# A change to a kernel

A Trainium2 kernel in raw Bass. Each change is traced through the code before it is run; then its result is given, and at the end why.

## The inputs

The reference program's inputs, by name, type and shape:

~~~text
x: float32 [8, 256, 512]
ctx_2048: float32 [8, 256, 512]
L0_xattn_Wh: float32 [4, 128, 128]
L0_xattn_wg_w: float32 [512, 512]
L0_xattn_wo_w: float32 [512, 512]
L0_xattn_gn_gamma: float32 [512]
L0_xattn_gn_beta: float32 [512]
L0_ffn_w1: float32 [1408, 512]
L0_ffn_w2: float32 [512, 1408]
L0_ffn_w3: float32 [1408, 512]
L1_xattn_Wi: float32 [1536, 16]
L1_xattn_bi: float32 [16]
L1_xattn_Wf: float32 [1536, 16]
L1_xattn_bf: float32 [16]
L1_xattn_ln_scale: float32 [512]
L1_ffn_norm_w: float32 [512]
L1_ffn_gate_w: float32 [32, 512]
L1_ffn_w13: float32 [32, 512, 512]
L1_ffn_w2: float32 [32, 256, 512]
L1_ffn_shared_gate_w: float32 [512, 256]
L1_ffn_shared_up_w: float32 [512, 256]
L1_ffn_shared_down_w: float32 [256, 512]
~~~

## The kernel

This version passes the check below. Parts that the changes do not touch are left out, as marked.

~~~python
from contextlib import ExitStack, contextmanager
import numpy as np
import concourse.bass as bass
from concourse import mybir
ALU = mybir.AluOpType
ACT = mybir.ActivationFunctionType
AX = mybir.AxisListType
F32 = mybir.dt.float32
BF16 = mybir.dt.bfloat16
I32 = mybir.dt.int32
U32 = mybir.dt.uint32
ds = bass.ds
P = 128
B, S, D = 8, 256, 512
KD = D // P
CB = S // P
T = B * S
NT = T // P
# ... lines 19 to 32 left out
NE, TOPK, FI = 32, 4, 256
CAP = 2 * T * TOPK // NE
RT = CAP // P
KI = FI // P
ROUTES = NE * RT
class Steps:
    def __init__(self, eng, sem):
        self.eng, self.sem, self.n, self.base = eng, sem, 0, 0
    def did(self, ins):
        ins.then_inc(self.sem, 1)
        self.n += 1
    def settle(self):
        self.eng.wait_ge(self.sem, self.base + self.n)
    def then(self, ins):
        self.did(ins)
        self.settle()
    @contextmanager
    def loop(self, lo, hi, per):
        before = self.n
        with self.eng.Fori(lo, hi) as i:
            self.base, self.n = (i - lo) * per + before, 0
            yield i
            assert self.n == per, f"{self.sem}: {self.n} steps in a round"
        self.base, self.n = 0, before + (hi - lo) * per
def shape_constants():
# ... lines 58 to 67 left out
    ident = np.eye(P, dtype=np.float32)
    future = np.where(r[:, None] <= r[None, :], 0.0, MASKED).astype(np.float32)
    before = (r[:, None] < r[None, :]).astype(np.float32)
# ... lines 71 to 76 left out
def program(nc, a, out, upto=99):
    with ExitStack() as top:
        held = [ExitStack(), []]
        def sem(name):
            held[1].append(held[0].enter_context(nc.semaphore(name)))
            return held[1][-1]
# ... lines 83 to 85 left out
                def _(pool):
                    nums = sorted(s.num for s in held[1])
                    runs = [n for n in nums if n - 1 not in nums]
                    for lo in runs:
                        hi = next(n for n in range(lo, 257) if n not in nums)
                        pool.sem_clear(range(lo, hi))
            held[0].close()
            held[:] = [ExitStack(), []]
        def scratch_dram(name, shape, dt=F32):
            return nc.dram_tensor(name, shape, dt, kind="Internal").ap()
        def psum(st, name, shape, dt=F32):
            return st.enter_context(nc.psum_tensor(name, shape, dt))
        def sbuf(st, name, shape, dt=F32):
            return st.enter_context(nc.sbuf_tensor(name, shape, dt))
        x = sbuf(top, "x_res", [P, NT, D])
        ident = sbuf(top, "ident", [P, P])
        powers = sbuf(top, "powers", [P, 2])
        x_rows = a["x"].rearrange("b (c p) d -> p (b c) d", p=P)
        ctx_rows = a["ctx_2048"].rearrange("b (c p) d -> p (b c) d", p=P)
        with ExitStack() as st:
            tern = {n: sbuf(st, f"tern_{n}", [P, KF * D], BF16) for n in ("w1", "w3", "w2")}
            w_mean = sbuf(st, "w_mean", [P, 3])
            raw = sbuf(st, "raw", [P, KF * D])
            with ExitStack() as sr:
                retention(nc, sr, sem, sbuf, psum, a, x, x_rows, ctx_rows, ident, powers, tern, w_mean, raw, upto)
            if upto >= 2:
                bit_ffn(nc, st, sem, sbuf, psum, x, ident, powers, tern, w_mean)
        clear_semaphores()
        if upto >= 3:
            with ExitStack() as st:
                mlstm(nc, st, sem, sbuf, psum, scratch_dram, a, x, ctx_rows, ident, powers, upto)
        if upto >= 4:
            with ExitStack() as st:
                experts(nc, st, sem, sbuf, psum, scratch_dram, a, x, ident, powers, out)
        else:
            dumped = sem("dumped")
            with nc.Block() as block:
                @block.sync
                def _(sp):
                    sp.dma_start(out.rearrange("b (c p) d -> p (b c) d", p=P), x[:]).then_inc(dumped, 16)
                    sp.wait_ge(dumped, 16)
        held[0].close()
class Norm:
# ... lines 129 to 136 left out
    def stats(self, steps, sources, eps):
# ... lines 138 to 144 left out
        self.nc.vector.tensor_scalar(self.ve[:, 0:len(sources)], self.mv[:, 0:len(sources), 1], eps, None,
                                     ALU.add).then_inc(self.var_ready, 1)
    def power(self, pool, powers, n, lanes):
        pool.wait_ge(self.var_ready, n)
        self.nc.gpsimd.tensor_tensor(self.rstd[:, 0:lanes], self.ve[:, 0:lanes],
                                     powers[:, 0:1].to_broadcast([P, lanes]), ALU.pow).then_inc(self.rstd_ready, 1)
def retention(nc, st, sem, sbuf, psum, a, x, x_rows, ctx_rows, ident, powers, tern, w_mean, raw, upto):
# ... lines 152 to 162 left out
    def load_raw(eng, j):
        src = a[f"L0_ffn_{names[j]}"].rearrange("(j p) d -> p j d", p=P)
        eng.dma_start(raw[:].rearrange("p (j d) -> p j d", j=src.shape[1]), src).then_inc(raw_in, 16)
    def abs_sum(act, j):
        act.wait_ge(raw_in, 16 * (j + 1))
        nc.scalar.activation(tern[names[j]][:], raw[:], ACT.Abs, accum_out=rsum[:, j:j + 1]).then_inc(abs_done, 1)
# ... lines 169 to 177 left out
    with ExitStack() as sa:
# ... lines 179 to 187 left out
        xt = sbuf(sa, "xt", [P, KD, S])
# ... lines 189 to 195 left out
        fill_done, dve_step = sem("fill_done"), sem("r_dve_step")
        setup_ps, setup_sb = sem("setup_ps"), sem("setup_sb")
        xn_ready, xt_ps, ct_ps, xt_sb, ct_sb = (sem(n) for n in ("xn_ready", "xt_ps", "ct_ps", "xt_sb", "ct_sb"))
        q_ps, v_ps, w_ps, q_sb, v_sb, w_sb = (sem(n) for n in ("q_ps", "v_ps", "w_ps", "q_sb", "v_sb", "w_sb"))
        scored, a_ready, ctx_used = sem("scored"), sem("a_ready"), sem("ctx_used")
        block = sa.enter_context(nc.Block())
        @block.sync
        def _(sp):
            sp.dma_start(x[:, 0:CB, :], x_rows[:, 0:CB, :]).then_inc(x_in[0], 16)
            sp.dma_start(ident[:], a["consts"][:, C_ID:C_ID + P]).then_inc(ident_in, 16)
# ... lines 206 to 220 left out
        def _(pool):
            steps = Steps(pool, pool_step)
            nc.gpsimd.memset(zeros[:], 0.0).then_inc(fill_done, 1)
            nc.gpsimd.memset(powers[:, 0:1], -0.5).then_inc(fill_done, 1)
            nc.gpsimd.memset(powers[:, 1:2], -1.0).then_inc(fill_done, 1)
            nc.gpsimd.memset(ones[:], 1.0).then_inc(fill_done, 1)
            pool.wait_ge(fill_done, 4)
            norm.power(pool, powers, 1, CB)
            with pool.Fori(0, B - 1) as b:
                norm.power(pool, powers, b + 2, CB)
            ternary(pool, steps, 0)
# ... lines 232 to 289 left out
        def _(pe):
# ... lines 291 to 304 left out
            def turn(dst, src, done):
                for k in range(KD):
                    last = nc.tensor.transpose(dst[:, k * P:(k + 1) * P], src[:, k * P:(k + 1) * P], ident[:])
                last.then_inc(done, 1)
# ... lines 309 to 354 left out
    with ExitStack() as sb_:
# ... lines 356 to 364 left out
        wo_in, dve_step = sem("wo_in"), sem("gn_dve_step")
        o_ps, y_ready, y_ps, y_scaled, z_ready, p_ps, x_added = (
            sem(n) for n in ("o_ps", "y_ready", "y_ps", "y_scaled", "z_ready", "p_ps", "x_added"))
        block = sb_.enter_context(nc.Block())
        @block.sync
        def _(sp):
            sp.dma_start(wo[:], a["L0_xattn_wo_w"].rearrange("(k p) n -> p k n", p=P)).then_inc(wo_in, 16)
            sp.dma_start(gam[:], a["L0_xattn_gn_gamma"].rearrange("(k p) -> p k", p=P),
                         allow_slow_non_contiguous=True).then_inc(wo_in, 16)
            sp.dma_start(bet[:], a["L0_xattn_gn_beta"].rearrange("(k p) -> p k", p=P),
                         allow_slow_non_contiguous=True).then_inc(wo_in, 16)
            load_raw(sp, 1)
            sp.wait_ge(pool_step, 2 * ROUND_STEPS)
            load_raw(sp, 2)
        @block.gpsimd
        def _(pool):
            steps = Steps(pool, pool_step)
            steps.n = ROUND_STEPS
            norm.power(pool, powers, 1, CB)
            norm.power(pool, powers, 2, CB)
            ternary(pool, steps, 1)
            with pool.Fori(2, B) as b:
                norm.power(pool, powers, b + 1, CB)
            ternary(pool, steps, 2)
# ... lines 389 to 441 left out
        def _(dve):
            steps = Steps(dve, dve_step)
            def normalise(b):
# ... lines 445 to 447 left out
                for c in range(CB):
                    nc.vector.tensor_scalar(y[:, c, :], o_bank[c][:], norm.mv[:, c, 0:1], norm.rstd[:, c:c + 1],
                                            ALU.subtract, ALU.mult).then_inc(y_ready, 1)
            def gate(b):
                for c in range(CB):
                    dve.wait_ge(y_scaled, 2 * b + c + 1)
                    z = zt[:, c, :].rearrange("p (k n) -> p k n", n=P)
                    nc.vector.tensor_tensor(z, z, wt[:, :, ds(S * b + c * P, P)], ALU.mult).then_inc(z_ready, 1)
            def residual(b):
                for c in range(CB):
                    dve.wait_ge(p_ps, 2 * b + c + 1)
                    nc.vector.tensor_tensor(x[:, ds(CB * b + c, 1), :], x[:, ds(CB * b + c, 1), :], p_bank[c][:],
                                            ALU.add).then_inc(x_added, 1)
            normalise(0)
            with steps.loop(0, B - 1, 4) as b:
                gate(b)
                normalise(b + 1)
                residual(b)
            gate(B - 1)
            residual(B - 1)
def bit_ffn(nc, st, sem, sbuf, psum, x, ident, powers, tern, w_mean):
    w1t = sbuf(st, "w1t", [P, KD, F0], BF16)
    w3t = sbuf(st, "w3t", [P, KD, F0], BF16)
    w2t = sbuf(st, "w2t", [P, KF, D], BF16)
    identb = sbuf(st, "identb", [P, P], BF16)
    xn = sbuf(st, "f_xn", [P, D])
    big = sbuf(st, "f_big", [P, 1])
    deq = sbuf(st, "f_deq", [P, 2])
# ... lines 476 to 494 left out
    dve_step, act_step = sem("f_dve_step"), sem("f_act_step")
# ... lines 496 to 502 left out
    for src, dst in (("w1", w1t), ("w3", w3t)):
        for k in range(KD):
            for j0 in range(0, KF, KA):
                n = min(KA, KF - j0)
                jobs.append(([tern[src][:, (j0 + j) * D + k * P:(j0 + j) * D + (k + 1) * P] for j in range(n)],
                             dst[:, k, j0 * P:(j0 + n) * P].rearrange("p (j n) -> p j n", n=P)))
    for f0 in range(0, KF, 2):
        n = min(2, KF - f0)
        jobs.append(([tern["w2"][:, m * F0 + (f0 + j) * P:m * F0 + (f0 + j + 1) * P] for j in range(n) for m in range(KD)],
                     w2t[:, f0:f0 + n, :].rearrange("p f (m n) -> p (f m) n", n=P)))
    block = st.enter_context(nc.Block())
    @block.gpsimd
    def _(pool):
        norm.power(pool, powers, 1, 1)
        with pool.Fori(1, NT) as t:
            norm.power(pool, powers, t + 1, 1)
    @block.tensor
    def _(pe):
        pe.wait_ge(idb_ready, 1)
        for n, (pieces, _) in enumerate(jobs):
# ... lines 523 to 534 left out
        def up(t, first=False):
            pe.wait_ge(xqt_sb, t + 1)
            for bank, wgt, done, freed in ((g_bank, w1t, g_ps, sil_ready), (u_bank, w3t, u_ps, u_used)):
                if not first:
                    pe.wait_ge(freed, t)
                for n in range(3):
                    lo, hi = 512 * n, min(512 * n + 512, F0)
                    for k in range(KD):
                        last = nc.tensor.matmul(bank[:, n, 0:hi - lo], xqt[:, k, :], wgt[:, k, lo:hi],
                                                start=k == 0, stop=k == KD - 1)
                last.then_inc(done, 1)
        def down(t):
            pe.wait_ge(hq_ready, t + 1)
            for k in range(KF):
                last = nc.tensor.transpose(tab[:, k, :] if k < KA else tbb[:, k - KA, :], hq[:, k * P:(k + 1) * P], identb[:])
                if k == KA - 1:
                    last.then_inc(hta_ps, 1)
            last.then_inc(htb_ps, 1)
            pe.wait_ge(hta_sb, t + 1)
            pe.wait_ge(htb_sb, t + 1)
            for k in range(KF):
                last = nc.tensor.matmul(ta[:], hqt[:, k, :], w2t[:, k, :], start=k == 0, stop=k == KF - 1)
            last.then_inc(o_ps, 1)
        turn_x(0)
        up(0, first=True)
# ... lines 560 to 573 left out
    def _(act):
        for n, (pieces, dst) in enumerate(jobs):
            if n % 2:
                act.wait_ge(wt_ps, n + 1)
                nc.scalar.copy(dst, (tab, tbb)[n % 2][:, 0:len(pieces), :]).then_inc(wt_sb[n % 2], 1)
        def copy_x(t):
            act.wait_ge(xqt_ps, t + 1)
            nc.scalar.copy(xqt[:], tbb[:, 0:KD, :]).then_inc(xqt_sb, 1)
# ... lines 582 to 587 left out
        def copy_h(t):
            act.wait_ge(hta_ps, t + 1)
            nc.scalar.copy(hqt[:, 0:KA, :], tab[:, 0:KA, :]).then_inc(hta_sb, 1)
            act.wait_ge(htb_ps, t + 1)
            nc.scalar.copy(hqt[:, KA:KF, :], tbb[:, 0:KF - KA, :]).then_inc(htb_sb, 1)
# ... lines 593 to 605 left out
    def _(dve):
        steps = Steps(dve, dve_step)
        nc.vector.tensor_copy(identb[:], ident[:]).then_inc(idb_ready, 1)
# ... lines 609 to 660 left out
def mlstm(nc, st, sem, sbuf, psum, scratch_dram, a, x, ctx_rows, ident, powers, upto):
# ... lines 662 to 669 left out
    with ExitStack() as sa:
# ... lines 671 to 681 left out
        stored = [sem(f"m_stored{u}") for u in range(2)]
        dve_step, xn_ready, xt_ps, ct_ps, xt_sb, ct_sb, g_ps, g_sb = (
            sem("m_" + n) for n in ("dve_step", "xn_ready", "xt_ps", "ct_ps", "xt_sb", "ct_sb", "g_ps", "g_sb"))
        block = sa.enter_context(nc.Block())
        @block.sync
        def _(sp):
# ... lines 688 to 695 left out
            def store(b, u):
                sp.wait_ge(xt_sb, 2 * b + 2)
                sp.dma_start(qt_d[ds(b, 1)].rearrange("b p n -> p (b n)"),
                             qt[:, u].rearrange("p k n -> p (k n)")).then_inc(stored[u], 16)
                sp.wait_ge(ct_sb, 2 * b + 2)
                sp.dma_start(kt_d[ds(b, 1)].rearrange("b p n -> p (b n)"),
                             kt[:, u].rearrange("p k n -> p (k n)")).then_inc(stored[u], 16)
                sp.wait_ge(g_sb, b + 1)
                for k in range(2):
                    sp.dma_start(gate_d[k, ds(b, 1)].rearrange("b h s -> (b h) s"),
                                 gts[k * NH:(k + 1) * NH, u, :]).then_inc(stored[u], 16)
# ... lines 707 to 716 left out
        def _(pool):
            with pool.Fori(0, B) as b:
                norm.power(pool, powers, b + 1, CB)
# ... lines 720 to 800 left out
    with ExitStack() as sg:
# ... lines 802 to 804 left out
        i_in, soft_ready, fl_in, dve_step, act_step, g_ready, fl_ready, t_ps, t_sb, negm_ready, negm_out = (
            sem("d_" + n) for n in ("i_in", "soft_ready", "fl_in", "dve_step", "act_step", "g_ready", "fl_ready",
                                    "t_ps", "t_sb", "negm_ready", "negm_out"))
        block = sg.enter_context(nc.Block())
        @block.sync
        def _(sp):
            sp.dma_start(fg[:], gate_d[1].rearrange("b h s -> (b h) s")).then_inc(i_in, 16)
            sp.dma_start(ig[:], gate_d[0].rearrange("b h s -> (b h) s")).then_inc(i_in, 16)
            sp.wait_ge(negm_ready, 1)
            sp.dma_start(negm_d, negm[:]).then_inc(negm_out, 16)
            sp.wait_ge(negm_out, 16)
        @block.scalar
        def _(act):
            steps = Steps(act, act_step)
            act.wait_ge(i_in, 32)
            steps.then(nc.scalar.activation(soft[:], fg[:], ACT.Abs))
            steps.then(nc.scalar.activation(soft[:], soft[:], ACT.Exp, scale=-1.0))
            nc.scalar.activation(soft[:], soft[:], ACT.Ln, bias=1.0).then_inc(soft_ready, 1)
            act.wait_ge(fl_in, 1)
            nc.scalar.activation(fl[:], fl[:], ACT.Exp, scale=-1.0).then_inc(fl_ready, 1)
# ... lines 825 to 840 left out
        def _(pe):
            for n, (src, ready) in enumerate(((g, g_ready), (fl, fl_ready))):
                pe.wait_ge(ready, 1)
                for c in range(CB):
                    last = nc.tensor.transpose(tg[:, (2 * n + c) * P:(2 * n + c + 1) * P], src[:, c * P:(c + 1) * P], ident[:])
                last.then_inc(t_ps, 1)
    GR = 2 * NG
    with ExitStack() as sh:
# ... lines 849 to 867 left out
        cst_in = sem("h_cst_in")
# ... lines 869 to 874 left out
        block = sh.enter_context(nc.Block())
# ... lines 876 to 901 left out
        def _(pool):
# ... lines 903 to 930 left out
            pool.sem_inc(x_added, OPEN_X)
# ... lines 932 to 938 left out
        def _(act):
# ... lines 940 to 948 left out
            def take(i, k):
# ... lines 950 to 953 left out
                nc.scalar.copy(hr[:, u, :, HG * g4:HG * (g4 + 1), :], pvb[par][:]).then_inc(h_sb, 1)
# ... lines 955 to 957 left out
            act.sem_inc(d_ready, OPEN_D)
            act.sem_inc(h_sb, OPEN_H)
# ... lines 960 to 971 left out
        def _(pe):
# ... lines 973 to 992 left out
            pe.sem_inc(pv_ps, OPEN_PV)
# ... lines 994 to 1002 left out
        def _(dve):
            steps = Steps(dve, dve_step)
            dve.wait_ge(cst_in, 32)
            def weigh(i, k):
# ... lines 1007 to 1010 left out
                nc.vector.scalar_tensor_tensor(cm[:, par], qk[:, :, 0:3 * P], float(DH) ** -0.5,
                                               dm[:, par].rearrange("p j c n -> p j (c n)"),
                                               ALU.mult, ALU.mult).then_inc(c_ready, 1)
            def divide(b, u, i):
# ... lines 1015 to 1020 left out
                nc.vector.tensor_tensor(hb[:], hr[:, u, :, :, 0:DH], nrm[:].unsqueeze(3).to_broadcast([P, CB, NH, DH]),
                                        ALU.mult).then_inc(h_read, 1)
                dve.wait_ge(h_read, OPEN_R + b + 1)
                steps.then(nc.vector.tensor_reduce(mu[:], hb[:], AX.X, ALU.add))
                nc.vector.tensor_scalar(mu[:], mu[:], 1.0 / DH, None, ALU.mult).then_inc(hc_in, 1)
            def variance(b):
                dve.wait_ge(sq_ready, b + 1)
                steps.then(nc.vector.tensor_reduce(var[:], sq[:], AX.X, ALU.add))
                nc.vector.tensor_scalar(var[:], var[:], 1.0 / DH, M_EPS, ALU.mult, ALU.add).then_inc(var_ready, 1)
            dve.sem_inc(c_ready, OPEN_C)
            dve.sem_inc(h_read, OPEN_R)
            with steps.loop(0, B // 2, 12) as i:
                for k in range(GR):
                    weigh(i, k)
                    if k == NG + 1:
                        divide(2 * i, 0, i)
                    if k == NG + 3:
                        variance(2 * i)
                divide(2 * i + 1, 1, i)
                variance(2 * i + 1)
def experts(nc, st, sem, sbuf, psum, scratch_dram, a, x, ident, powers, out):
    r_d = scratch_dram("r_d", [T, D])
    eo_d = scratch_dram("eo_d", [NE * CAP, D])
    logits = sbuf(st, "logits", [P, NT, NE])
# ... lines 1045 to 1050 stand in the diff
    w13_in = [sem(f"w13_in{u}") for u in range(2)]
    w2_in = [sem(f"w2_in{u}") for u in range(2)]
    def load_w13(eng, e, u):
        eng.dma_start(w13[:, u], a["L1_ffn_w13"][ds(e, 1)].rearrange("e (k p) f -> p (e k) f", p=P)).then_inc(w13_in[u], 16)
    def load_w2(eng, e, u):
        eng.dma_start(w2[:, u], a["L1_ffn_w2"][ds(e, 1)].rearrange("e (k p) f -> p (e k) f", p=P)).then_inc(w2_in[u], 16)
    with ExitStack() as sa:
        nw = sbuf(sa, "norm_w", [P, D])
        gw = sbuf(sa, "gate_w", [NE, D])
        gwt = sbuf(sa, "gate_wt", [P, KD, NE])
        sg = sbuf(sa, "sh_gate", [P, KD, FI])
# ... lines 1062 to 1071 left out
        av = sbuf(sa, "e_av", [P, KI, S])
# ... lines 1073 to 1078 left out
        (e_in, w_in, gwt_ps, gwt_sb, dve_step, xl_ready, base_ready, ms_ready, me_ready, rr_ready, r_ready, r_free,
         r_ps, rt_sb, l_ps, l_sb, g_ps, u_ps, sil_ready, av_ready, d_ps, added) = (
            sem("e_" + n) for n in ("in", "w_in", "gwt_ps", "gwt_sb", "dve_step", "xl_ready", "base_ready", "ms_ready",
# ... lines 1082 to 1085 left out
        block = sa.enter_context(nc.Block())
        @block.sync
        def _(sp):
# ... lines 1089 to 1097 left out
            sp.sem_inc(r_free, OPEN)
            with sp.Fori(0, B // 2) as i:
                for u in range(2):
                    b = 2 * i + u
                    sp.wait_ge(r_ready, b + 1)
                    sp.dma_start(r_d[ds(S * b, S), :].rearrange("(c p) d -> p c d", p=P), r[:, u]).then_inc(r_out[u], 16)
                    sp.wait_ge(r_out[u], 16 * i + 16)
                    sp.sem_inc(r_free, 1)
        @block.gpsimd
        def _(pool):
            pool.sem_inc(base_ready, OPEN)
            with pool.Fori(0, B) as b:
                norm.power(pool, powers, b + 1, CB)
                pool.wait_ge(me_ready, b + 1)
                nc.gpsimd.tensor_tensor(rr[:], me[:], powers[:, 0:1].to_broadcast([P, CB]), ALU.pow).then_inc(rr_ready, 1)
                pool.wait_ge(xl_ready, b + 1)
                xb = x[:, ds(CB * b, CB), :]
                nc.gpsimd.tensor_tensor(xb, xb, xl[:], ALU.add).then_inc(base_ready, 1)
        @block.vector
        def _(dve):
            steps = Steps(dve, dve_step)
            dve.sem_inc(av_ready, OPEN)
            dve.wait_ge(gwt_ps, 1)
            nc.vector.tensor_copy(gwt[:], lbank[:, 0:KD * NE].rearrange("p (k n) -> p k n", n=NE)).then_inc(gwt_sb, 1)
            dve.wait_ge(e_in, 32)
            def prepare(b, u):
# ... lines 1124 to 1131 left out
                nc.vector.tensor_scalar(me[:], ms[:], 1.0 / D, M_EPS, ALU.mult, ALU.add).then_inc(me_ready, 1)
# ... lines 1133 to 1138 left out
            def finish(b):
                dve.wait_ge(l_ps, b + 1)
                nc.vector.tensor_copy(logits[:, ds(CB * b, CB), :],
                                      lbank[:, 0:CB * NE].rearrange("p (c n) -> p c n", n=NE)).then_inc(l_sb, 1)
# ... lines 1143 to 1145 left out
                nc.vector.tensor_tensor(av[:], gsil[:], ubank[:], ALU.mult).then_inc(av_ready, 1)
# ... lines 1147 to 1153 left out
            dve.sem_inc(added, 1)
            dve.sem_inc(l_sb, 1)
# ... lines 1156 to 1163 left out
        def _(act):
# ... lines 1165 to 1169 left out
            def silu(b):
# ... lines 1171 to 1175 left out
                act.wait_ge(av_ready, OPEN + b)
                nc.scalar.activation(gsil[:], gbank[:], ACT.Silu).then_inc(sil_ready, 1)
# ... lines 1178 to 1183 left out
        def _(pe):
# ... lines 1185 to 1188 left out
            pe.sem_inc(r_ps, OPEN)
            pe.sem_inc(d_ps, OPEN)
            pe.wait_ge(gwt_sb, 1)
            pe.wait_ge(w_in, 48)
            def batch(b, u):
# ... lines 1194 to 1211 left out
                pe.wait_ge(av_ready, OPEN + b + 1)
# ... lines 1213 to 1221 left out
    with ExitStack() as sr:
# ... lines 1223 to 1234 left out
        offs = sbuf(sr, "rt_offs", [P, NT, NE])
        pos = sbuf(sr, "rt_pos", [P, NT, NE])
        prod = sbuf(sr, "rt_prod", [P, TOPK, NT, NE])
        pk = sbuf(sr, "rt_pk", [P, NT, TOPK])
        pi = sbuf(sr, "rt_pi", [P, NT, TOPK], I32)
        li = sbuf(sr, "rt_li", [P, NT, TOPK], I32)
        bi = sbuf(sr, "rt_bi", [P, NT, TOPK], I32)
        lo = sbuf(sr, "rt_lo", [P, NT * TOPK])
        hi = sbuf(sr, "rt_hi", [P, NT * TOPK])
        inb = sbuf(sr, "rt_inb", [P, NT * TOPK])
        sf = sbuf(sr, "rt_sf", [P, NT * TOPK])
        ohlo = sbuf(sr, "rt_ohlo", [P, 2, TOPK, P])
        ohhi = sbuf(sr, "rt_ohhi", [P, 2, TOPK, P])
# ... lines 1248 to 1257 stand in the diff
        def _(sp):
            sp.dma_start(cst[:], a["consts"][:, C_BEF:C_ALL]).then_inc(cst_in, 16)
        @block.gpsimd
        def _(pool):
            nc.gpsimd.memset(onesb[:], 1.0).then_inc(fills, 1)
            nc.gpsimd.memset(zerob[:], 0.0).then_inc(fills, 1)
        @block.scalar
        def _(act):
            act.wait_ge(ex_in, 1)
            nc.scalar.activation(ex[:], ex[:], ACT.Exp).then_inc(ex_ready, 1)
        @block.tensor
        def _(pe):
            pe.sem_inc(hot_used, 2)
            pe.wait_ge(fills, 2)
            nc.tensor.matmul(tab[:], zerob[:], zerob[:], start=True, stop=False, skip_group_check=True)
# ... lines 1273 to 1278 stand in the diff
                    for k in range(TOPK):
                        last = nc.tensor.matmul(tab[:], ohlo[:, u, k, :], ohhi[:, u, k, :], start=False, stop=False,
                                                skip_group_check=True)
                    last.then_inc(hot_used, 1)
        @block.vector
        def _(dve):
            steps = Steps(dve, dve_step)
            dve.wait_ge(cst_in, 16)
            nc.vector.tensor_copy(beforeb[:], bef).then_inc(mask_ready, 1)
            for t in range(NT):
                steps.did(nc.vector.max(m8[:, t, :], logits[:, t, :]))
# ... lines 1290 to 1292 left out
            nc.vector.tensor_tensor(ex[:], m8[:, :, 0:TOPK], m8[:, :, 0:1].to_broadcast([P, NT, TOPK]),
                                    ALU.subtract).then_inc(ex_in, 1)
            steps.settle()
            steps.then(nc.vector.tensor_copy(ef[:], i8[:, :, 0:TOPK]))
            for k in range(TOPK):
                steps.did(nc.vector.tensor_tensor(oh[:, k], iota[:, 0:NE].unsqueeze(1).to_broadcast([P, NT, NE]),
                                                  ef[:, :, k:k + 1].to_broadcast([P, NT, NE]), ALU.is_equal))
            steps.settle()
            steps.then(nc.vector.tensor_tensor(mask[:], oh[:, 0], oh[:, 1], ALU.add))
            steps.then(nc.vector.tensor_tensor(mask[:], mask[:], oh[:, 2], ALU.add))
            nc.vector.tensor_tensor(maskb[:].rearrange("p (t n) -> p t n", n=NE), mask[:], oh[:, 3], ALU.add).then_inc(mask_ready, 1)
            steps.then(nc.vector.memset(offs[:, 0, :], 0.0))
            dve.wait_ge(ex_ready, 1)
            steps.then(nc.vector.tensor_reduce(es[:], ex[:], AX.X, ALU.add))
            steps.then(nc.vector.reciprocal(es[:], es[:]))
            steps.did(nc.vector.tensor_tensor(wk[:], ex[:], es[:].unsqueeze(2).to_broadcast([P, NT, TOPK]), ALU.mult))
# ... lines 1309 to 1314 stand in the diff
            steps.settle()
            for k in range(TOPK):
                steps.did(nc.vector.tensor_reduce(pk[:, :, k], prod[:, k], AX.X, ALU.add))
            steps.settle()
            flat = lambda v: v[:].rearrange("p t k -> p (t k)")
            steps.did(nc.vector.tensor_copy(pi[:], pk[:]))
            steps.did(nc.vector.tensor_scalar(sf[:], flat(pk), float(CAP - 1), None, ALU.min))
            steps.then(nc.vector.tensor_scalar(inb[:], flat(pk), float(CAP), None, ALU.is_lt))
            steps.did(nc.vector.tensor_scalar(li[:], pi[:], P - 1, None, ALU.bitwise_and))
            steps.then(nc.vector.tensor_scalar(bi[:], pi[:], P.bit_length() - 1, None, ALU.arith_shift_right))
# ... lines 1325 to 1327 left out
            steps.then(nc.vector.scalar_tensor_tensor(hi[:], flat(ef), float(RT), hi[:], ALU.mult, ALU.add))
            steps.then(nc.vector.scalar_tensor_tensor(hi[:], hi[:], 1.0, inb[:], ALU.add, ALU.mult))
            steps.then(nc.vector.tensor_scalar(hi[:], hi[:], -1.0, None, ALU.add))
            with dve.Fori(0, NT // 2) as i:
                for u in range(2):
                    t = 2 * i + u
                    dve.wait_ge(hot_used, t + 1)
                    for k in range(TOPK):
                        c = ds(TOPK * t + k, 1)
                        nc.vector.tensor_scalar(ohlo[:, u, k, :], iota, lo[:, c], None, ALU.is_equal)
# ... lines 1338 to 1499 stand in the diff
        y = sbuf(sc, "c_y", [P, 2, D])
        got = [sem(f"c_got{u}") for u in range(2)]
        y_out = [sem(f"c_out{u}") for u in range(2)]
        sx_ready, dve_step, y_ready, y_free = (sem("c_" + n) for n in ("sx_ready", "dve_step", "y_ready", "y_free"))
        out_rows = out.rearrange("b (c p) d -> p (b c) d", p=P)
        block = sc.enter_context(nc.Block())
        @block.gpsimd
        def _(pool):
            with pool.Fori(0, NT // 2) as i:
                for u in range(2):
                    t = 2 * i + u
                    pool.wait_ge(y_ready, t + 1)
                    nc.gpsimd.tensor_copy(sx[u][:], slot[:, ds(TOPK * t, TOPK)]).then_inc(sx_ready, 1)
                    pool.wait_ge(sx_ready, t + 1)
                    nc.gpsimd.tensor_tensor(carry[:, u:u + 1], powers[:, 0:1], powers[:, 0:1], ALU.mult)
                    for k in range(TOPK):
                        nc.gpsimd.indirect_dma_start(
                            out=rows[u][:, k, :], out_offset=None, in_=eo_d,
                            in_offset=bass.IndirectOffsetOnAxis(ap=sx[u][:, k:k + 1], axis=0),
                            bounds_check=NE * CAP - 1, oob_is_err=False).then_inc(got[u], 16)
        @block.vector
        def _(dve):
            steps = Steps(dve, dve_step)
            dve.sem_inc(y_ready, 2)
            with steps.loop(0, NT // 2, 2 * (TOPK - 1)) as i:
                for u in range(2):
                    t = 2 * i + u
                    dve.wait_ge(got[u], 16 * TOPK * (i + 1))
                    dve.wait_ge(y_free, t + 1)
                    for k in range(TOPK):
                        ins = nc.vector.scalar_tensor_tensor(
# ... lines 1531 to 1537 left out
        def _(sp):
            sp.sem_inc(y_free, 2)
            with sp.Fori(0, NT // 2) as i:
                for u in range(2):
                    t = 2 * i + u
                    sp.wait_ge(y_ready, 2 + t + 1)
                    sp.dma_start(out_rows[:, ds(t, 1), :].rearrange("p o d -> p (o d)"), y[:, u]).then_inc(y_out[u], 16)
                    sp.wait_ge(y_out[u], 16 * i + 16)
                    sp.sem_inc(y_free, 1)
# ... lines 1547 to 1562 left out
~~~

## The check

Each version is built for the chip and then run in the instruction-level simulator with its race detector on. The run must end, and the outputs must be finite and agree with the reference within bounds. A version can fail by a data race, a semaphore race, a deadlock, NaN or inf, wrong values, a read of memory that it has not written, or a refusal by the build. The simulator fills memory that was never written with NaN and refuses most reads of bytes that still belong to an earlier tile.

## Change 1, to the kernel above

~~~diff
--- before.py
+++ after.py
@@ -1045,6 +1045,9 @@
     route = sbuf(st, "route", [P, ROUTES], I32)
     slot = sbuf(st, "slot", [P, NT * TOPK], I32)
     wk = sbuf(st, "wk", [P, NT, TOPK])
+    unit_tile = sbuf(st, "unit_tile", [P, ROUTES + 2], I32)
+    unit_ends = sbuf(st, "unit_ends", [P, NE], I32)
+    rounds = sbuf(st, "rounds", [P, 1], I32)
     carry = sbuf(st, "carry", [P, 2])
     w13 = sbuf(st, "w13", [P, 2, KD, 2 * FI])
     w2 = sbuf(st, "w2", [P, 2, KI, D])
@@ -1248,10 +1251,19 @@
         rank_bank = psum(sr, "rt_rank", [P, 512])
         cnt_bank = psum(sr, "rt_cnt", [P, 512])
         tab = psum(sr, "rt_tab", [P, P])
+        tile_bank = psum(sr, "rt_tile", [P, P])
+        tiles = sbuf(sr, "rt_tiles", [P, NE])
+        tiles_i = sbuf(sr, "rt_tiles_i", [P, NE], I32)
+        ends = sbuf(sr, "rt_ends", [P, NE])
+        past = sbuf(sr, "rt_past", [P, NE])
+        unit = sbuf(sr, "rt_unit", [P, 1])
+        utile = sbuf(sr, "rt_utile", [P, 1])
+        utile_w = sbuf(sr, "rt_utile_w", [P, P])
+        fill = sbuf(sr, "rt_fill", [P, 2])
         bef, iota, tok = cst[:, 0:P], cst[:, P:2 * P], cst[:, 2 * P:2 * P + NT]
-        cst_in, dve_step, step2, ex_in, ex_ready, mask_ready, ranked, hot_ready, hot_used, tab_ps = (
+        cst_in, dve_step, step2, ex_in, ex_ready, mask_ready, ranked, hot_ready, hot_used, tile_ps = (
             sem("rt_" + n) for n in ("cst_in", "dve_step", "step2", "ex_in", "ex_ready", "mask_ready", "ranked",
-                                     "hot_ready", "hot_used", "tab_ps"))
+                                     "hot_ready", "hot_used", "tile_ps"))
         fills = sem("rt_fills")
         block = sr.enter_context(nc.Block())
         @block.sync
@@ -1273,6 +1285,8 @@
             pe.wait_ge(mask_ready, 2)
             nc.tensor.matmul(rank_bank[:], beforeb[:], maskb[:], start=True, stop=True)
             nc.tensor.matmul(cnt_bank[:], onesb[:], maskb[:], start=True, stop=True).then_inc(ranked, 1)
+            pe.wait_ge(mask_ready, 3)
+            nc.tensor.matmul(tile_bank[:], utile_w[:], ident[:], start=True, stop=True).then_inc(tile_ps, 1)
             with pe.Fori(0, NT // 2) as i:
                 for u in range(2):
                     pe.wait_ge(hot_ready, 2 * i + u + 1)
@@ -1309,6 +1323,23 @@
             dve.wait_ge(ranked, 1)
             for t in range(NT - 1):
                 steps.then(nc.vector.tensor_tensor(offs[:, t + 1, :], offs[:, t, :], cnt_bank[:, t * NE:(t + 1) * NE], ALU.add))
+            steps.then(nc.vector.tensor_tensor(tiles[:], offs[:, NT - 1, :], cnt_bank[:, (NT - 1) * NE:NT * NE], ALU.add))
+            steps.then(nc.vector.tensor_scalar(tiles[:], tiles[:], float(CAP), float(P - 1), ALU.min, ALU.add))
+            steps.then(nc.vector.tensor_copy(tiles_i[:], tiles[:]))
+            steps.then(nc.vector.tensor_scalar(tiles_i[:], tiles_i[:], P.bit_length() - 1, None, ALU.arith_shift_right))
+            steps.then(nc.vector.tensor_copy(tiles[:], tiles_i[:]))
+            steps.did(nc.vector.tensor_scalar(unit[:], tok[:, 0:1], float(T), None, ALU.add))
+            steps.then(nc.vector.tensor_tensor_scan(ends[:], tiles[:], offs[:, 0, :], 0.0, ALU.add, ALU.add))
+            steps.did(nc.vector.tensor_copy(unit_ends[:], ends[:]))
+            steps.did(nc.vector.tensor_scalar(past[:], ends[:], unit[:], None, ALU.is_le))
+            steps.then(nc.vector.tensor_scalar(tiles[:], tiles[:], -1.0, float(RT), ALU.mult, ALU.add))
+            steps.did(nc.vector.tensor_scalar(rounds[:], unit_ends[:, NE - 1:NE], 1, None, ALU.add))
+            steps.then(nc.vector.tensor_tensor(past[:], past[:], tiles[:], ALU.mult))
+            steps.did(nc.vector.tensor_scalar(rounds[:], rounds[:], 1, None, ALU.arith_shift_right))
+            steps.then(nc.vector.tensor_reduce(utile[:], past[:], AX.X, ALU.add))
+            steps.then(nc.vector.tensor_scalar(utile[:], utile[:], unit[:], float(ROUTES - 1), ALU.add, ALU.min))
+            nc.vector.tensor_copy(utile_w[:], utile[:].to_broadcast([P, P])).then_inc(mask_ready, 1)
+            steps.did(nc.vector.memset(fill[:], float(ROUTES - 1)))
             steps.then(nc.vector.tensor_tensor(pos[:], offs[:], rank_bank[:].rearrange("p (t n) -> p t n", n=NE), ALU.add))
             for k in range(TOPK):
                 steps.did(nc.vector.tensor_tensor(prod[:, k], oh[:, k], pos[:], ALU.mult))
@@ -1338,162 +1369,138 @@
                         last = nc.vector.tensor_scalar(ohhi[:, u, k, :], iota, hi[:, c], tok[:, ds(t, 1)],
                                                        ALU.is_equal, ALU.mult)
                     last.then_inc(hot_ready, 1)
+            dve.wait_ge(tile_ps, 1)
+            steps.did(nc.vector.tensor_copy(unit_tile[:, 0:ROUTES], tile_bank[:]))
+            steps.did(nc.vector.tensor_copy(unit_tile[:, ROUTES:], fill[:]))
             dve.wait_ge(hot_used, 2 + NT)
             steps.then(nc.vector.tensor_scalar(route[:], tab[:], float(T), None, ALU.add))
     with ExitStack() as se:
-        ix = [sbuf(se, f"x_ix{u}", [P, RT], I32) for u in range(2)]
-        xg = [sbuf(se, f"x_g{u}", [P, RT, D]) for u in range(2)]
-        xt = sbuf(se, "x_t", [P, KD, CAP])
-        gs = sbuf(se, "x_gs", [P, KI, CAP])
-        av = sbuf(se, "x_av", [P, KI, CAP])
-        eo = sbuf(se, "x_eo", [P, 2, RT, D])
-        abank = [psum(se, f"x_a{j}", [P, CAP]) for j in range(4)]
-        bbank = [psum(se, f"x_b{j}", [P, CAP]) for j in range(4)]
-        got = [sem(f"x_got{u}") for u in range(2)]
-        eo_out = [sem(f"x_out{u}") for u in range(2)]
-        (fills, ix_ready, xt_ps, xt_a, xt_d, gu_ps, gs_ready, av_ready, eo_ps, eo_a, eo_d_, eo_free) = (
-            sem("x_" + n) for n in ("fills", "ix_ready", "xt_ps", "xt_a", "xt_d", "gu_ps", "gs_ready", "av_ready",
-                                    "eo_ps", "eo_a", "eo_d", "eo_free"))
-        O2, O4, O8 = 2, 4, 8
+        ix = [sbuf(se, f"x_ix{s}", [P, 1], I32) for s in range(2)]
+        xg = [sbuf(se, f"x_g{s}", [P, D]) for s in range(2)]
+        xt = [sbuf(se, f"x_t{s}", [P, KD, P]) for s in range(2)]
+        gs = [sbuf(se, f"x_gs{s}", [P, FI]) for s in range(2)]
+        av = [sbuf(se, f"x_av{s}", [P, FI]) for s in range(2)]
+        avt = [sbuf(se, f"x_avt{s}", [P, KI, P]) for s in range(2)]
+        eo = [sbuf(se, f"x_eo{s}", [P, D]) for s in range(2)]
+        xbank = [psum(se, f"x_xb{s}", [P, D]) for s in range(2)]
+        hbank = [psum(se, f"x_h{s}", [P, 2 * FI]) for s in range(2)]
+        abank = [psum(se, f"x_ab{s}", [P, FI]) for s in range(2)]
+        obank = [psum(se, f"x_o{s}", [P, D]) for s in range(2)]
+        got = [sem(f"x_got{s}") for s in range(2)]
+        eo_out = [sem(f"x_out{s}") for s in range(2)]
+        fills, ix_ready, w_ready, xt_ps, xt_sb, h_ps, gs_ready, av_ready, at_ps, at_sb, eo_ps, eo_sb = (
+            sem("x_" + n) for n in ("fills", "ix_ready", "w_ready", "xt_ps", "xt_sb", "h_ps", "gs_ready", "av_ready",
+                                    "at_ps", "at_sb", "eo_ps", "eo_sb"))
         block = se.enter_context(nc.Block())
+        def count(eng):
+            return eng.value_load(rounds[0:1, 0:1], min_val=1, max_val=ROUTES // 2)
+        def tile_of(eng, j):
+            return eng.value_load(unit_tile[0:1, ds(j, 1)], min_val=0, max_val=ROUTES - 1)
         @block.gpsimd
         def _(pool):
-            for u in range(2):
-                nc.gpsimd.memset(xg[u][:], 0.0).then_inc(fills, 1)
+            for s in range(2):
+                nc.gpsimd.memset(xg[s][:], 0.0).then_inc(fills, 1)
             pool.wait_ge(fills, 2)
-            with pool.Fori(0, NE // 2) as i:
-                for u in range(2):
-                    e = 2 * i + u
-                    pool.wait_ge(xt_ps, O8 + 4 * (e - 2) + 4)
-                    nc.gpsimd.tensor_copy(ix[u][:], route[:, ds(RT * e, RT)]).then_inc(ix_ready, 1)
-                    pool.wait_ge(ix_ready, e + 1)
-                    nc.gpsimd.tensor_tensor(carry[:, u:u + 1], powers[:, 0:1], powers[:, 0:1], ALU.mult)
-                    for q in range(RT):
-                        nc.gpsimd.indirect_dma_start(
-                            out=xg[u][:, q, :], out_offset=None, in_=r_d,
-                            in_offset=bass.IndirectOffsetOnAxis(ap=ix[u][:, q:q + 1], axis=0),
-                            bounds_check=T - 1, oob_is_err=False).then_inc(got[u], 16)
+            n = count(pool)
+            with pool.Fori(0, n + 1) as i:
+                for s in range(2):
+                    j = 2 * i + s
+                    nc.gpsimd.tensor_copy(ix[s][:], route[:, ds(tile_of(pool, j), 1)]).then_inc(ix_ready, 1)
+                    pool.wait_ge(ix_ready, j + 1)
+                    pool.wait_ge(xt_ps, j)
+                    nc.gpsimd.tensor_tensor(carry[:, s:s + 1], powers[:, 0:1], powers[:, 0:1], ALU.mult)
+                    nc.gpsimd.indirect_dma_start(
+                        out=xg[s][:], out_offset=None, in_=r_d,
+                        in_offset=bass.IndirectOffsetOnAxis(ap=ix[s][:], axis=0),
+                        bounds_check=T - 1, oob_is_err=False).then_inc(got[s], 16)
         @block.sync
         def _(sp):
-            sp.sem_inc(eo_free, O2)
-            def store(i, u):
-                e = 2 * i + u
-                sp.wait_ge(eo_a, O2 + 2 * e + 2)
-                sp.wait_ge(eo_d_, O2 + 2 * e + 2)
-                sp.dma_start(eo_d[ds(CAP * e, CAP), :].rearrange("(q p) d -> p q d", p=P), eo[:, u]).then_inc(eo_out[u], 16)
-            def stored(i, u):
-                sp.wait_ge(eo_out[u], 16 * i + 16)
-                sp.sem_inc(eo_free, 1)
+            def arrived(i, u):
+                sp.wait_ge(w13_in[u], 16 * i + 16)
+                sp.wait_ge(w2_in[u], 16 * i + 16)
+                sp.sem_inc(w_ready, 1)
             with sp.Fori(0, NE // 2 - 1) as i:
                 for u in range(2):
                     e = 2 * i + u
-                    sp.wait_ge(gu_ps, 4 * e + 4)
+                    arrived(i, u)
+                    sp.wait_ge(eo_ps, sp.value_load(unit_ends[0:1, ds(e, 1)], min_val=0, max_val=ROUTES))
                     load_w13(sp, e + 2, u)
-                    sp.wait_ge(eo_ps, O4 + 4 * e + 4)
                     load_w2(sp, e + 2, u)
-                    store(i, u)
-                    stored(i, u)
-            for u in range(2):
-                store(NE // 2 - 1, u)
-                stored(NE // 2 - 1, u)
+            arrived(NE // 2 - 1, 0)
+            arrived(NE // 2 - 1, 1)
         @block.tensor
         def _(pe):
-            def turn(i, u):
-                pe.wait_ge(got[u], 16 * RT * (i + 1))
+            def turn(i, s):
+                pe.wait_ge(got[s], 16 * i + 16)
                 for k in range(KD):
-                    for q in range(RT):
-                        last = nc.tensor.transpose(abank[k][:, q * P:(q + 1) * P], xg[u][:, q, k * P:(k + 1) * P], ident[:])
-                    last.then_inc(xt_ps, 1)
-            def up(i, u):
-                e = 2 * i + u
-                pe.wait_ge(w13_in[u], 16 * i + 16)
-                pe.wait_ge(xt_a, 2 * e + 2)
-                pe.wait_ge(xt_d, 2 * e + 2)
-                for j in range(4):
-                    f = (j % 2) * KI + j // 2
-                    pe.wait_ge((eo_a, eo_d_)[j % 2], O2 + 2 * e - 2 + j // 2 + 1)
-                    for k in range(KD):
-                        last = nc.tensor.matmul(bbank[j][:], w13[:, u, k, f * P:(f + 1) * P], xt[:, k, :],
-                                                start=k == 0, stop=k == KD - 1)
-                    last.then_inc(gu_ps, 1)
-            def down(i, u):
-                e = 2 * i + u
-                pe.wait_ge(w2_in[u], 16 * i + 16)
-                pe.wait_ge(av_ready, O2 + 2 * e + 2)
-                for q in range(RT):
-                    for f in range(KI):
-                        last = nc.tensor.matmul(bbank[q][:], av[:, f, q * P:(q + 1) * P], w2[:, u, f, :],
-                                                start=f == 0, stop=f == KI - 1)
-                    last.then_inc(eo_ps, 1)
-            pe.sem_inc(xt_ps, O8)
-            pe.sem_inc(eo_ps, O4)
+                    last = nc.tensor.transpose(xbank[s][:, k * P:(k + 1) * P], xg[s][:, k * P:(k + 1) * P], ident[:])
+                last.then_inc(xt_ps, 1)
+            def up(i, s):
+                e = tile_of(pe, 2 * i + s) // RT
+                pe.wait_ge(w_ready, e + 1)
+                pe.wait_ge(xt_sb, 2 * i + s + 1)
+                for k in range(KD):
+                    last = nc.tensor.matmul(hbank[s][:], xt[s][:, k, :], w13[:, ds(e % 2, 1), k, :],
+                                            start=k == 0, stop=k == KD - 1)
+                last.then_inc(h_ps, 1)
+                return e % 2
+            def turn_act(i, s):
+                pe.wait_ge(av_ready, 2 * i + s + 1)
+                for f in range(KI):
+                    last = nc.tensor.transpose(abank[s][:, f * P:(f + 1) * P], av[s][:, f * P:(f + 1) * P], ident[:])
+                last.then_inc(at_ps, 1)
+            def down(i, s, half):
+                pe.wait_ge(at_sb, 2 * i + s + 1)
+                pe.wait_ge(eo_sb, 2 * i + s)
+                for f in range(KI):
+                    last = nc.tensor.matmul(obank[s][:], avt[s][:, f, :], w2[:, ds(half, 1), f, :],
+                                            start=f == 0, stop=f == KI - 1)
+                last.then_inc(eo_ps, 1)
             pe.wait_ge(fills, 2)
             turn(0, 0)
-            with pe.Fori(0, NE // 2 - 1) as i:
-                up(i, 0)
-                turn(i, 1)
-                down(i, 0)
-                up(i, 1)
-                turn(i + 1, 0)
-                down(i, 1)
-            i = NE // 2 - 1
-            up(i, 0)
-            turn(i, 1)
-            down(i, 0)
-            up(i, 1)
-            down(i, 1)
+            turn(0, 1)
+            n = count(pe)
+            with pe.Fori(0, n) as i:
+                half = [up(i, 0), up(i, 1)]
+                for s in range(2):
+                    turn_act(i, s)
+                    turn(i + 1, s)
+                    down(i, s, half[s])
         @block.scalar
         def _(act):
-            def turned(e):
-                for n in range(2):
-                    act.wait_ge(xt_ps, O8 + 4 * e + 2 * n + 1)
-                    nc.scalar.copy(xt[:, 2 * n, :], abank[2 * n][:]).then_inc(xt_a, 1)
-            def expert(i, u, final=False):
-                e = 2 * i + u
-                for f in range(KI):
-                    act.wait_ge(gu_ps, 4 * e + 2 * f + 1)
-                    act.wait_ge(av_ready, 2 * e + f + 1)
-                    nc.scalar.activation(gs[:, f, :], bbank[2 * f][:], ACT.Silu).then_inc(gs_ready, 1)
-                if not final:
-                    turned(e + 1)
-                act.wait_ge(eo_free, e + 1)
-                for n in range(2):
-                    act.wait_ge(eo_ps, O4 + 4 * e + 2 * n + 1)
-                    nc.scalar.copy(eo[:, u, 2 * n, :], bbank[2 * n][:]).then_inc(eo_a, 1)
-            act.sem_inc(eo_a, O2)
-            turned(0)
-            with act.Fori(0, NE // 2 - 1) as i:
-                expert(i, 0)
-                expert(i, 1)
-            expert(NE // 2 - 1, 0)
-            expert(NE // 2 - 1, 1, final=True)
+            def turned(i, s):
+                act.wait_ge(xt_ps, 2 * i + s + 1)
+                nc.scalar.copy(xt[s][:], xbank[s][:].rearrange("p (k n) -> p k n", n=P)).then_inc(xt_sb, 1)
+            turned(0, 0)
+            turned(0, 1)
+            n = count(act)
+            with act.Fori(0, n) as i:
+                for s in range(2):
+                    act.wait_ge(h_ps, 2 * i + s + 1)
+                    act.wait_ge(av_ready, 2 * i + s)
+                    nc.scalar.activation(gs[s][:], hbank[s][:, 0:FI], ACT.Silu).then_inc(gs_ready, 1)
+                for s in range(2):
+                    turned(i + 1, s)
+                    act.wait_ge(eo_ps, 2 * i + s + 1)
+                    act.wait_ge(eo_out[s], 16 * i)
+                    nc.scalar.copy(eo[s][:], obank[s][:]).then_inc(eo_sb, 1)
+                    act.wait_ge(eo_sb, 2 * i + s + 1)
+                    act.dma_start(eo_d[ds(P * tile_of(act, 2 * i + s), P), :], eo[s][:]).then_inc(eo_out[s], 16)
+            for s in range(2):
+                act.wait_ge(eo_out[s], 16 * n)
+                nc.scalar.copy(eo[s][:, 0:1], xt[s][:, 0, 0:1])
         @block.vector
         def _(dve):
-            def turned(e):
-                for n in range(2):
-                    dve.wait_ge(xt_ps, O8 + 4 * e + 2 * n + 2)
-                    nc.vector.tensor_copy(xt[:, 2 * n + 1, :], abank[2 * n + 1][:]).then_inc(xt_d, 1)
-            def expert(i, u, final=False):
-                e = 2 * i + u
-                for f in range(KI):
-                    dve.wait_ge(gu_ps, 4 * e + 2 * f + 2)
-                    dve.wait_ge(gs_ready, 2 * e + f + 1)
-                    dve.wait_ge(eo_ps, O4 + 4 * e)
-                    nc.vector.tensor_tensor(av[:, f, :], gs[:, f, :], bbank[2 * f + 1][:], ALU.mult).then_inc(av_ready, 1)
-                if not final:
-                    turned(e + 1)
-                dve.wait_ge(eo_free, e + 1)
-                for n in range(2):
-                    dve.wait_ge(eo_ps, O4 + 4 * e + 2 * n + 2)
-                    nc.vector.tensor_copy(eo[:, u, 2 * n + 1, :], bbank[2 * n + 1][:]).then_inc(eo_d_, 1)
-            dve.sem_inc(eo_d_, O2)
-            dve.sem_inc(av_ready, O2)
-            turned(0)
-            with dve.Fori(0, NE // 2 - 1) as i:
-                expert(i, 0)
-                expert(i, 1)
-            expert(NE // 2 - 1, 0)
-            expert(NE // 2 - 1, 1, final=True)
+            n = count(dve)
+            with dve.Fori(0, n) as i:
+                for s in range(2):
+                    dve.wait_ge(gs_ready, 2 * i + s + 1)
+                    dve.wait_ge(at_ps, 2 * i + s)
+                    nc.vector.tensor_tensor(av[s][:], gs[s][:], hbank[s][:, FI:2 * FI], ALU.mult).then_inc(av_ready, 1)
+                for s in range(2):
+                    dve.wait_ge(at_ps, 2 * i + s + 1)
+                    dve.wait_ge(eo_ps, 2 * i + s)
+                    nc.vector.tensor_copy(avt[s][:], abank[s][:].rearrange("p (f n) -> p f n", n=P)).then_inc(at_sb, 1)
     with ExitStack() as sc:
         sx = [sbuf(sc, f"c_sx{u}", [P, TOPK], I32) for u in range(2)]
         rows = [sbuf(sc, f"c_rows{u}", [P, TOPK, D]) for u in range(2)]
~~~

### Trace

1. Hunks.
   - Persistent `unit_tile`, `unit_ends`, `rounds` (I32) are added in `experts`.
   - Routing gains PSUM `tile_bank`, scratch tiles, and `tile_ps` in place of `tab_ps`.
   - PE gains a wait on `mask_ready` 3 and one matmul.
   - DVE gains about 17 steps, then two copies into `unit_tile`.
   - The expert block is rewritten per 128-row unit: `xbank`, `hbank`, `abank`, `obank` (two each), 16 semaphores, and runtime trip counts.

2. Constants: T=2048, CAP=512, RT=4, ROUTES=128, NT=16. `tiles` = (min(count,512)+127)>>7. Counts come from `onesb`, so every partition agrees. `offs[:, 0, :]` is zero, so the scan gives inclusive ends. `route` adds T to the token sum, which means `tok` holds token−T, so `unit` = p.

3. Mapping. `past` is ends <= unit. `utile` = unit + sum over past experts of (4 − tiles). With tiles 2,3: ends 2,5; unit 2 gives 2+2=4, the first tile of expert 1. Unit U gives U+128−U=128, clipped to 127. The matmul `utile_w.T @ ident` puts utile[n] in column n of every row, all small integers.

4. DVE ordering. `past` reads `ends` and `unit`, both settled by the scan's `then`. The `tiles` rewrite is settled before `past*tiles`. `rounds` is written by a `did`, settled by the next `then`, and shifted after it. `utile` is settled before `utile_w`. `fill` settles with `pos`. The `unit_tile` copies settle with the last `then` on `route`. Each read has a completed producer.

5. `mask_ready` is 1 (`beforeb`), 2 (`maskb`), 3 (`utile_w`), all from DVE in order. PE stops at 3 before its hot loop; DVE reaches the `utile_w` copy without needing `hot_used`, so no cycle forms.

6. Does `tile_bank` disturb `tab`? If both lay in one bank, `start=True` would clear `tab`'s bits; the Trainium skill's PSUM page says bits are cleared, not data. `tab` holds zeros, so the next overwrite equals an add. DVE's later read of `tile_bank` against PE's writes of `tab` would however collide. Likewise `abank` is 1 KiB per tensor. Padded to banks, the expert block uses exactly 8. Whether `psum_tensor` pads is not in the printed lines; this stays a risk.

7. Sizes. U ≤ 8192/128 + 32 = 96, so n = (U+1)>>1 ≤ 48, within `max_val=64`. Pool's largest j is 2n+1, under 130 even at n=64. Buffer growth in routing is about 1.5 KiB, and the expert block shrinks.

8. Pool. j=0: copy `ix[0]`, wait `xt_ps` 0, gather. j=2 rewrites `ix[0]` before its own wait; is gather 0 still reading it? At j=1 the pool waited `xt_ps` ≥ 1, and turn 0 waited `got[0]` ≥ 16, so gather 0 had landed. `xg[s]` at j needs turn j−2; the wait on j covers it. Gathers total 2n+2, as do PE turns (2 before, 2n inside) and `turned` copies.

9. PE, i=0. `up(0,0)` waits `w_ready` and `xt_sb` 1; `up(0,1)` waits `xt_sb` 2. `turn_act(0,0)` waits `av_ready` 1. `turn(1,0)` overwrites `xbank[0]`, whose reader is covered by `xt_sb` 1. `down(0,0)` waits `at_sb` 1. Then `turn_act(0,1)`, `turn(1,1)`, and `down(0,1)` with `eo_sb` ≥ 1.

10. ACT, i=0. Silu 0 (`h_ps` 1), silu 1 (`h_ps` 2, `av_ready` 1). `turned(1,0)` needs `xt_ps` 3. Then `eo_ps` 1, copy, `eo_sb` 1, store, which lets `down(0,1)` go; `turned(1,1)` needs `xt_ps` 4, issued before that down. DVE: av 0 (`gs_ready` 1), av 1 (`gs_ready` 2, `at_ps` 1 from `turn_act(0,0)`), avt 0 (`at_ps` 1), avt 1 (`at_ps` 2, `eo_ps` 1). `down(0,0)` needs only avt 0. No cycle.

11. Reuse at a middle trip, unit j. `hbank[s]`: PE passed `av_ready` for j−2, and av follows `gs_ready`. `abank[s]`: PE passed `at_sb` in the earlier down. `obank[s]`: `eo_sb` ≥ j. `avt[s]`: `eo_ps` ≥ j. `av[s]`: `at_ps` ≥ j. `gs[s]`: `av_ready` ≥ j. `xt[s]`: `xt_ps` for the later turn follows `up` on PE, which completes in order. `eo[s]`: `eo_out[s]` ≥ 16i, one store in flight per semaphore.

12. Weights. Load e+2 follows `eo_ps` ≥ `unit_ends[e]`, so both matmul groups of expert e and all below are complete. If unit 2i is expert e and 2i+1 is e+1, `w_ready` ≥ e+2 needs `eo_ps` ≥ ends[e−1] ≤ 2i, met by earlier downs. If expert e+1 had no tokens and the pair were e and e+2, `up(i,1)` would need `down(i,0)`, which stands behind it: a hang. With a mean of 256 routes per expert, an empty expert seems unlikely.

13. Odd U: the padding unit computes tile 127 with expert 31, `w_ready` 32. If expert 31 had over 384 routes, units U−1 and U would both store tile 127 unordered; also unlikely.

14. Unwritten `eo_d` rows: the gather uses `sf` = min(pos, 511). A valid position lies in a computed tile; a clipped one implies a full expert with 4 tiles. The slot formula itself is left out. Stale `xg` rows are finite after the memset.

15. Layout. `hbank` columns 0:256 are gate and 256:512 up, matching the old f=(j%2)*KI+j//2. `w13[:, ds(e % 2, 1), k, :]` is [P,1,512] against [P,512]; `residual` mixes such shapes in a tensor op, but matmul acceptance is not shown. Register `//`, `%` and a runtime Fori bound also rest on the builder.

16. End: ACT waits `eo_out[s]` 16n, then copies from `xt[s]`; that `xt` write precedes an `eo` copy already awaited by `eo_sb` on the in-order ACT queue. `eo[s]` is free after the store.

17. Weighing: no certain fault. The riskiest accesses are `abank` pairs and `tile_bank` beside `tab`, if tensors share banks (B), then an empty expert (D) and builder limits (H). The riskiest new reuse, `ix[s]`, is closed by `pool.wait_ge(xt_ps, j)` of the preceding unit. The forecast is a pass.

Verdict before the run: it passes the check (chance of passing: 74 in 100).

### Result

The version deadlocked.

~~~text
DeadlockException: Deadlock detected!
simulate(): machine quiescent with 6 timeline(s) still parked — deadlock:
  Core 0: PE waits for SP, SP waits for PE.
  The program has branches, so an instruction said to be still to come may never run.
  Core 0: PE is stuck at I-4313 (RegisterAlu, just before kernel.py:1443): x_w_ready (Sem162) is 1 and must be >= 2. SP I-4146 (EventSemaphore, just before kernel.py:1426) adds 1 on each pass of its loop, and SP is stuck in that loop at I-4918; 3 more instructions would add to it.
  Core 0: SP is stuck at I-4918 (FusedRegOps, just before kernel.py:1057): x_eo_ps (Sem154) is 2 and must be >= 3. PE I-4374 (Matmult, kernel.py:1456) adds 1 on each pass of its loop, and PE is stuck in that loop at I-4313; 1 more instruction would add to it.
  Core 0: ACT is stuck at I-4431 (EventSemaphore, just before kernel.py:1481): x_h_ps (Sem159) is 3 and must be >= 4. PE I-4293 (Matmult, kernel.py:1443) adds 1 on each pass of its loop, and PE is stuck in that loop at I-4313; 1 more instruction would add to it.
  Core 0: PL is stuck at I-4125 (TensorTensor, kernel.py:1411): x_xt_ps (Sem161) is 4 and must be >= 5. PE I-4358 (Matmult, kernel.py:1436) adds 1 on each pass of its loop, and PE is stuck in that loop at I-4313; 1 more instruction would add to it.
  Core 0: DVE is stuck at I-4529 (EventSemaphore, just before kernel.py:1499): x_gs_ready (Sem158) is 3 and must be >= 4. ACT I-4427 (Activation, kernel.py:1481) adds 1 on each pass of its loop, and ACT is stuck in that loop at I-4431; 1 more instruction would add to it.
~~~

## Trying a fix

PE holds in `up(1, 1)`: `x_w_ready` is 1 and must reach 2, so unit 3 belongs to expert 1. SP holds before `load_w13`: `x_eo_ps` is 2 and must reach 3, so `unit_ends` of expert 0 is 3 and unit 2 is its last tile. The third `eo_ps` comes from `down(1, 0)`, which PE issues after both `up` calls. SP raises `w_ready` to 2 only in `arrived(0, 1)`, placed after its wait for 3. The placement of `arrived(i, u)` before that wait but after the previous expert's one closes the cycle; step 12 counted `ends[e-1]` where the code asks for `ends[e]`. A repair can announce expert e+1 before waiting for expert e to end. Reordering SP does so without changing PE's pairing; the ACT, Pool and DVE waits only follow PE.

~~~diff
--- before.py
+++ after.py
@@ -1420,13 +1420,13 @@
                 sp.wait_ge(w2_in[u], 16 * i + 16)
                 sp.sem_inc(w_ready, 1)
+            arrived(0, 0)
+            arrived(0, 1)
             with sp.Fori(0, NE // 2 - 1) as i:
                 for u in range(2):
                     e = 2 * i + u
-                    arrived(i, u)
                     sp.wait_ge(eo_ps, sp.value_load(unit_ends[0:1, ds(e, 1)], min_val=0, max_val=ROUTES))
                     load_w13(sp, e + 2, u)
                     load_w2(sp, e + 2, u)
-            arrived(NE // 2 - 1, 0)
-            arrived(NE // 2 - 1, 1)
+                    arrived(i + 1, u)
         @block.tensor
         def _(pe):
~~~

Both initial loads are announced first, and expert e+2 follows `unit_ends[e]`. A pair of experts e and e+1 then needs only `unit_ends[e-1]`, at most 2i, which earlier `down` calls supply. `w_ready` still totals 32, and each load on a half follows the wait for the preceding one. Space is unchanged. An empty expert could still hang, a full expert 31 with odd U could race on tile 127, and later trips are untested; a pass remains likely. Chance of passing: 84 in 100.

The patched version passed the check.

The pass confirms that announcing expert e+1 before the wait on expert e ends the cycle; the patched version was not run on a chip. It cures the fault, and PE's pairing stays. It gives up an overlap: SP issues the loads of expert e+3 only after those of e+2 have landed. Still to mend is the `tiles` count, which lets an empty expert have no tile; the pass does not show that such routing is safe.

## Why change 1 failed

What decides is the count that each signal stands behind. Before the patch, `w_ready` e+2 stood behind `unit_ends[e]` for e up to 29, so an odd `unit_ends[e]` in that range was enough to hang. SP's loop ends there, so expert 31 is signalled without a wait on `unit_ends[30]`. This follows from the code.

Before the change, PE waited for `w13_in[u]` and `w2_in[u]` itself, with no SP signal between. A chip would likely hang too: the Trainium skill's page on debugging hangs lists unsatisfiable semaphore waits as a cause.

The trace in hindsight. Step 12 went wrong. It says "`w_ready` ≥ e+2 needs `eo_ps` ≥ ends[e−1]", where the failing order needs ends[e]. That is 2i+1 when the pair straddles experts, while PE can have signalled only 2i. The same step places the loads behind ends[e] correctly but did not place the next `arrived` behind that wait. Step 9 ran only i=0, and step 11's middle trip checked buffers, so neither tried a pair with two experts.

The empty-expert hang of step 12 is a second path (not run), and it remains in the patched version: with e+1 empty and unit 2i the last of expert e, the signal for e+2 stands behind ends[e]. A lower bound of one tile per expert in `tiles` would close it.

The doubled, unordered store of tile 127 in step 13 also remains possible (not run). Both stores would carry the same values in the rows of real routes, while rows whose gather is skipped keep what each `xg` buffer held before.

To carry over. When one engine signals a resource's arrival in the same loop that waits for the previous user's completion, and the consumer issues two units before finishing either, place a pair across the resource boundary and compare the count the signal needs with the count already reachable.
